# A change to a kernel

A Trainium2 kernel in raw Bass. Each change is traced through the code before it is run; then its result is given, and at the end why.

## The inputs

From the reference program:

~~~python
kernel_name = 'mk_xattn_ffn_d4_seqx_r8_7e9906'
~~~

The reference program's inputs, by name, type and shape:

~~~text
x: float32 [8, 128, 256]
ctx_2048: float32 [8, 128, 256]
L0_xattn_ln_w: float32 [256]
L0_xattn_ln_b: float32 [256]
L0_xattn_wq: float32 [2048, 256]
L0_xattn_wq_scale: float32 []
L0_xattn_q_in_scale: float32 [256]
L0_xattn_wqx: float32 [2048, 256]
L0_xattn_wqx_scale: float32 []
L0_xattn_qx_in_scale: float32 [256]
L0_xattn_wk: float32 [1024, 256]
L0_xattn_wk_scale: float32 []
L0_xattn_k_in_scale: float32 [256]
L0_xattn_wv: float32 [1024, 256]
L0_xattn_wv_scale: float32 []
L0_xattn_v_in_scale: float32 [256]
L0_xattn_w_kv_x: float32 [2048, 256]
L0_xattn_qln_w: float32 [128]
L0_xattn_qln_b: float32 [128]
L0_xattn_kln_w: float32 [128]
L0_xattn_kln_b: float32 [128]
L0_xattn_qxln_w: float32 [128]
L0_xattn_qxln_b: float32 [128]
L0_xattn_kxln_w: float32 [128]
L0_xattn_kxln_b: float32 [128]
L0_xattn_wproj: float32 [256, 4096]
L0_xattn_proj_w_scale: float32 []
L0_xattn_proj_in_scale: float32 []
L0_xattn_proj_smooth: float32 [4096]
L0_ffn_gate_weight: float32 [32, 256]
L0_ffn_gate_up_proj: float32 [32, 192, 256]
L0_ffn_down_proj: float32 [32, 256, 96]
L0_ffn_layer_alpha: float32 []
L1_xattn_q_w: float32 [256, 2048]
L1_xattn_q_b: float32 [2048]
L1_xattn_k_w: float32 [256, 2048]
L1_xattn_k_b: float32 [2048]
L1_xattn_v_w: float32 [256, 2048]
L1_xattn_v_b: float32 [2048]
L1_xattn_ki_w: float32 [256, 2048]
L1_xattn_ki_b: float32 [2048]
L1_xattn_vi_w: float32 [256, 2048]
L1_xattn_vi_b: float32 [2048]
L1_xattn_o_w: float32 [2048, 256]
L1_xattn_o_b: float32 [256]
L1_xattn_nq_s: float32 [2048]
L1_xattn_nkt_s: float32 [2048]
L1_xattn_nki_s: float32 [2048]
L1_ffn_Wr: float32 [256, 8]
L1_ffn_br: float32 [8]
L1_ffn_Wd: float32 [8, 256, 16]
L1_ffn_bd: float32 [8, 16]
L1_ffn_Wu: float32 [8, 16, 256]
L1_ffn_bu: float32 [8, 256]
L2_xattn_Wh: float32 [2, 128, 128]
L2_xattn_wg_w: float32 [256, 256]
L2_xattn_wo_w: float32 [256, 256]
L2_xattn_gn_gamma: float32 [256]
L2_xattn_gn_beta: float32 [256]
L2_ffn_w1: float32 [1024, 256]
L2_ffn_w2: float32 [256, 1024]
L3_xattn_Wq: float32 [256, 2048]
L3_xattn_Wk: float32 [256, 512]
L3_xattn_Wv: float32 [256, 512]
L3_xattn_Wo: float32 [2048, 256]
L3_xattn_q_norm_w: float32 [128]
L3_xattn_k_norm_w: float32 [128]
L3_ffn_gate_w: float32 [8, 256]
L3_ffn_w1: float32 [8, 256, 176]
L3_ffn_w2: float32 [8, 176, 256]
L3_ffn_w3: float32 [8, 256, 176]
L3_ffn_sw1: float32 [256, 176]
L3_ffn_sw2: float32 [176, 256]
L3_ffn_sw3: float32 [256, 176]
~~~

## The kernel

This version passes the check below. Parts that the changes do not touch are left out, as marked.

~~~python
from contextlib import ExitStack, contextmanager
import concourse.bass as bass
import numpy as np
from concourse import mybir
from concourse.alu_op_type import AluOpType as ALU
F32 = mybir.dt.float32
F32R = mybir.dt.float32r
BF16 = mybir.dt.bfloat16
U16 = mybir.dt.uint16
ACT = mybir.ActivationFunctionType
X = mybir.AxisListType.X
P = 128
TILES = 8
D = 256
KC = D // P
BANK = 512
HU = BANK // P
SCALE = float(P) ** -0.5
FP8_MAX = 448.0
FP8_MIN_NORMAL = 2.0 ** -6
ROUND_3_BITS = 1.5 * 2.0 ** 20
ROUND_INT = 1.5 * 2.0 ** 23
EARLY, FIRST_UP = 2, 3
# ... lines 24 to 44 stand in the diff
    return buf[:, bass.ds(t, 1), :].rearrange("p a n -> p (a n)")
def heads(bank):
    return bank[:, :].rearrange("p (h d) -> p h d", d=P)
def along(vec, n):
    return vec.unsqueeze(2).broadcast_to([P, vec.shape[1], n])
VECTORS = {
    "L0_xattn_ln_w": 2, "L0_xattn_ln_b": 2,
    "L0_xattn_q_in_scale": 2, "L0_xattn_qx_in_scale": 2, "L0_xattn_k_in_scale": 2, "L0_xattn_v_in_scale": 2,
    "L0_xattn_qln_w": 1, "L0_xattn_qln_b": 1, "L0_xattn_kln_w": 1, "L0_xattn_kln_b": 1,
    "L0_xattn_qxln_w": 1, "L0_xattn_qxln_b": 1, "L0_xattn_kxln_w": 1, "L0_xattn_kxln_b": 1,
    "L0_xattn_proj_smooth": 32,
    "L1_xattn_q_b": 16, "L1_xattn_ki_b": 16, "L1_xattn_nq_s": 16, "L1_xattn_nki_s": 16,
    "L1_ffn_bd": 1, "L2_xattn_gn_gamma": 2, "L2_xattn_gn_beta": 2,
    "L3_xattn_q_norm_w": 1, "L3_xattn_k_norm_w": 1,
}
SCALARS = ["L0_xattn_wq_scale", "L0_xattn_wqx_scale", "L0_xattn_wk_scale", "L0_xattn_wv_scale",
           "L0_xattn_proj_w_scale", "L0_xattn_proj_in_scale", "L0_ffn_layer_alpha"]
def column_starts():
    at, start = {}, 0
    for name, n in list(VECTORS.items()) + [(s, 1) for s in SCALARS]:
        at[name] = (start, n)
        start += n
    return at, start
COLUMNS, N_COLUMNS = column_starts()
class Resident:
    def __init__(self, mem):
        self.x = mem.sb("x", [TILES, D])
        self.ident = mem.sb("ident", [P])
        self.ones = mem.sb("ones", [P])
        self.minus_half = mem.sb("minus_half", [TILES])
        self.ident16 = mem.sb("ident16", [P], BF16)
        self.stats = mem.sb("token_stats", [TILES, 6])
        self.moments = mem.sb("token_moments", [TILES, 2])
        self.f_var = mem.sb("f_var", [TILES])
# ... lines 79 to 84 stand in the diff
        self.l3_xn_t = self.l3_q_rows = self.l3_squares = None
        self.l0_weights = mem.nc.dram_tensor("l0f_weights", (32, TILES * P), F32, kind="Internal").ap()
        self.l3_weights = mem.nc.dram_tensor("l3f_weights", (9, TILES * P), F32, kind="Internal").ap()
        self.wa = None
        self.wb = mem.sb("weights_b", [8192])
        self.banks = [mem.bank(f"bank{i}") for i in range(8)]
    def col(self, name, i=0, n=1):
        start = COLUMNS[name][0] + i
        return self.cols[:, start:start + n]
def view(region, start, *shape):
    n = int(np.prod(shape))
    part = region[:, start:start + n]
    if len(shape) == 2:
        part = part.rearrange("p (a b) -> p a b", b=shape[1])
    if len(shape) == 3:
        part = part.rearrange("p (a b c) -> p a b c", b=shape[1], c=shape[2])
    return part
def token_moments(v, res, src, tiles):
    v.drain()
    for i, t in enumerate(tiles):
        v.bn_stats(res.stats[:, i, :], tile_of(src, t))
    v.drain()
# ... lines 107 to 109 left out
def march(vts, steps, work):
    last = max(s for _, due in work for s in due)
    for g in range(vts * steps + last):
        for function, due in work:
            for k, s in enumerate(due):
                b, left = divmod(g - s, steps)
                if left == 0 and 0 <= b < vts:
                    function(b, k)
class Steady:
    def __init__(self, mem, name, per_tile, before=0):
        self.sem = mem.sem(name)
        self.per_tile, self.before = per_tile, before
    def at(self, b, count):
        return b * self.per_tile + count - self.before
    def wait(self, eng, value):
        if value > 0:
            eng.wait_ge(self.sem, value)
def layer0_attention(nc, top, res, w, before):
    PASSES, VTS = 2, 2 * TILES
    UNITS = [("k", 0), ("q", 0), ("k", 1), ("q", 1), ("v", 0), ("q", 2), ("v", 1), ("q", 3)]
    STEPS = len(UNITS)
    NORMED = [i for i, unit in enumerate(UNITS) if unit[0] != "v"]
    PLAIN = [i for i, unit in enumerate(UNITS) if unit[0] == "v"]
    QUERY = [i for i, unit in enumerate(UNITS) if unit[0] == "q"]
    NN, NV, NA = len(NORMED), len(PLAIN), len(QUERY)
# ... lines 135 to 141 stand in the diff
        wv = [mem.sb("wv_" + part, [KC, 1024], F32R) for part in ("high", "low")]
        wkx = mem.sb("wkx", [KC, 1024])
        wvx = mem.sb("wvx", [KC, 1024])
        raw_q, raw_p = view(res.wb, 0, KC, 2048), view(res.wb, 4096, 16, D)
        raw_kv = {"k": view(res.wb, 0, KC, 1024), "v": view(res.wb, 2048, KC, 1024)}
        ln_t = mem.sb("ln_t", [KC, TILES * P])
        work = mem.sb("work", [4, BANK])
        rows = work[:, :, :].rearrange("p a (b n) -> p (a b) n", n=D)
        norm_rows = work[:, 0:2, :]
        probs = work[:, 2:4, :]
        q_t = mem.sb("q_t", [BANK])
        k_t = mem.sb("k_t", [2, BANK])
        values = mem.sb("values", [2, BANK])
        probs_t = mem.sb("probs_t", [BANK])
        cat = mem.sb("cat", [2, BANK], F32R)
        squares = mem.sb("squares", [HU, P + 1])
        stepped = mem.sb("stepped", [BANK])
        xq = mem.sb("xq", [2, 3, KC, P], F32R)
        yq16 = mem.sb("yq16", [3 * D], BF16)
        mq16 = mem.sb("mq16", [3 * D], BF16)
        e16 = mem.sb("e16", [BANK], BF16)
# ... lines 163 to 208 left out
        projected = Steady(mem, "l0a_projected", STEPS)
# ... lines 210 to 237 left out
        def bank_of(b, i):
            return proj_bank[(b * STEPS + i) % 3]
        at_norm, at_plain, at_query = NORMED, PLAIN, QUERY
        def later(due, n):
            return [s + n for s in due]
        LAST_X = TILES - 1
        F_TILE = VTS - 1
        F_ROWS_TILE, F_ROWS = VTS - 2, [8, 11, 12]
# ... lines 246 to 248 left out
        def in_tile(tile, function, due):
            def at_step(b, k):
                if b == tile:
                    function(k)
            return at_step, due
# ... lines 254 to 263 left out
        block = mem.ctx.enter_context(nc.Block())
# ... lines 265 to 290 left out
        def _(pe):
# ... lines 292 to 300 left out
            def project(b, i):
                kind, u = UNITS[i]
                core = b >= TILES
                G = b * STEPS + i
                if G >= 3:
                    pb, pi = divmod(G - 3, STEPS)
# ... lines 307 to 384 left out
            def first_up(k):
                if k == 0:
                    norm_done.wait(pe, norm_done.at(VTS - 1, NN))
                    values_done.wait(pe, values_done.at(VTS - 1, NV))
                    turned_out.wait(pe, turned_out.at(VTS - 1, NN))
# ... lines 390 to 398 left out
            march(VTS, STEPS, [(turn_probs, later(at_query, 7)), (score, later(at_query, 4)),
                               (mix, later(at_query, 8)), in_tile(F_TILE, turn_first, F_TURN),
                               in_tile(F_TILE, first_up, F_UP), (project_out, later(at_query, 11)),
                               (turn, later(at_norm, 3)), (project, range(STEPS))])
        @block.vector
        def _(v):
# ... lines 405 to 484 left out
            def quantise(b, i):
                b += 1
                if b == VTS or i >= quant_parts(b):
# ... lines 488 to 512 left out
            def round_mixed(b, a):
# ... lines 514 to 552 left out
            march(VTS, STEPS, [(variance, later(at_norm, 1)), (row_inverse, later(at_query, 5)),
                               (row_max, later(at_query, 4)), (normalise, later(at_norm, 2)),
                               (add_to_x, [at_query[-1] + 11]), (swap_low, later(at_query, 3)),
                               (round_mixed, later(at_query, 8)), (prepare, range(STEPS)), (quantise, [4, 6, 8]),
                               in_tile(KV_TILE, centre_keys, KV_CENTRE), in_tile(KV_TILE, low_kv, KV_LOW),
                               in_tile(Q_TILE, centre_queries, Q_CENTRE),
                               in_tile(EARLY_TILE, quantise_early, EARLY_QUANT),
                               in_tile(F_ROWS_TILE, first_rows, F_ROWS)])
        @block.scalar
        def _(act):
# ... lines 563 to 566 left out
            for t in range(TILES):
                act.wait_ge(rows_turned, t + 1)
                for c in range(KC):
                    done = act.activation(ln_t[:, c, t * P:(t + 1) * P], proj_bank[t % 2][:, c * P:(c + 1) * P],
                                          ACT.Identity, scale=res.col("L0_xattn_ln_w", c), bias=res.col("L0_xattn_ln_b", c))
# ... lines 572 to 601 left out
            def scale_input(b, i):
                b += 1
                if b == VTS or i >= quant_parts(b):
# ... lines 605 to 622 left out
            def keep_turned(b, n):
# ... lines 624 to 626 left out
                if kind == "q":
                    scored.wait(act, scored.at(b, u))
                    act.activation(q_t[:], turn_bank[:], ACT.Identity, scale=q_affine[:, core, 0:1],
                                   bias=q_affine[:, core, 1:2]).then_inc(turned_out.sem, 1)
                else:
                    scored.wait(act, scored.at(b - 1, 2 * u + 2))
                    name = "kln" if core else "kxln"
                    act.activation(k_t[:, u, :], turn_bank[:], ACT.Identity, scale=res.col(f"L0_xattn_{name}_w"),
                                   bias=res.col(f"L0_xattn_{name}_b")).then_inc(turned_out.sem, 1)
            def exponentials(b, a):
# ... lines 637 to 640 left out
                for h in range(HU):
                    done = act.activation(probs[:, a % 2, h * P:(h + 1) * P], score_bank[:, h * P:(h + 1) * P],
                                          ACT.Exp, bias=neg_max[:, a, h:h + 1], accum_out=row_sum[:, a, h:h + 1])
# ... lines 644 to 676 left out
            march(VTS, STEPS, [(exponentials, later(at_query, 5)), (scale_probs, later(at_query, 6)), (scale_input, [1, 3, 7]),
                               (keep_values, later(at_plain, 1)), (keep_turned, later(at_norm, 3)),
                               (prepare, range(STEPS)), (keep_probs, later(at_query, 7)), (square, at_norm),
                               in_tile(KV_TILE, high_kv, KV_HIGH),
                               in_tile(EARLY_TILE, scale_early, EARLY_SCALE),
                               (swap_high, later(at_query, 2)), (swap_out_high, later(at_query, 11)),
                               in_tile(F_TILE, keep_first, F_TURN)])
            act.activation(q_t[:, 0:1], q_t[:, 0:1], ACT.Silu)
        @block.gpsimd
        def _(g):
# ... lines 687 to 696 left out
            def quantise(b, i):
                b += 1
                if b == VTS or i >= quant_parts(b):
                    return
                quant_split.wait(g, quant_split.at(b, i + 1))
                projected.wait(g, projected.at(b - 2, STEPS))
# ... lines 703 to 710 left out
            def rstd(b, n):
                m = b * NN + n
                var_ready.wait(g, m + 1)
                norm_done.wait(g, m - 1)
                g.tensor_tensor(head_rstd[:, m % 2, :], head_var[:, m % 2, :], res.minus_half[:, 0:HU], ALU.pow)\
                 .then_inc(rstd_ready.sem, 1)
            def round_mixed(b, a):
                cat_split.wait(g, cat_split.at(b, a + 1))
                projected_out.wait(g, projected_out.at(b, a - 1))
                round_to(y16[:], m16[:], cat[:, a % 2, :], BANK, mixed_taken.sem).then_inc(cat_done.sem, 1)
            def out_low(p, a, half):
                g.wait_ge(p_high, p * NA + a + 1)
                rows_of = slice(a * HU + 2 * half, a * HU + 2 * half + 2)
                done = g.tensor_tensor(wp[1][:, rows_of, :], raw_p[:, rows_of, :], wp[0][:, rows_of, :].bitcast(F32),
                                       ALU.subtract)
                if half:
                    done.then_inc(p_low, 1)
            def out_low_first(k):
                out_low(0, k // 2, k % 2)
            def out_low_second(k):
                out_low(1, k // 2, k % 2)
            def first_rstd(_):
# ... lines 733 to 739 stand in the diff
class Gate:
    def __init__(self, mem, res, name, n, weights, norm, bank):
        self.res, self.n, self.weights, self.norm, self.bank = res, n, weights, norm, bank
        self.logits = mem.sb(name + "_logits", [TILES, n])
        self.probs = mem.sb(name + "_probs", [TILES, n])
        self.work = [mem.sb(f"{name}_work{i}", [TILES, n]) for i in range(4)]
        self.row = [mem.sb(f"{name}_row{i}", [TILES]) for i in range(2)]
        self.top8 = mem.sb(name + "_top8", [TILES, 8])
        self.bias = None
        self.logits_made = mem.sem(name + "_logits_made")
        self.shifted = mem.sem(name + "_shifted")
        self.exp_done = mem.sem(name + "_exp_done")
    def view(self):
        return self.bank[:, 0:TILES * self.n].rearrange("p (t e) -> p t e", e=self.n)
    def tensor(self, pe):
        for t in range(TILES):
            for c in range(KC):
                mm = pe.matmul(self.view()[:, t, :], self.norm.out[:, c, t * P:(t + 1) * P], self.weights[:, c, :],
                               start=(c == 0), stop=(c == KC - 1))
        mm.then_inc(self.logits_made, 1)
    def scalar(self, a):
        a.wait_ge(self.shifted, 1)
        a.activation(self.probs[:], self.logits[:], ACT.Exp).then_inc(self.exp_done, 1)
    def softmax(self, v, bias=None):
        v.wait_ge(self.logits_made, 1)
        logits = self.view()
        if bias is not None:
            row, number = bias
# ... lines 768 to 806 left out
        v.drain()
        v.tensor_tensor(scratch, first, self.probs[:], ALU.mult)
        v.drain()
        return scratch
def layer0_experts(nc, top, res, w, bias, before):
    E, NCH, INTER = 32, 24, 96
    HALVES, HALF = 2, 4 * P
    NF = HALVES * NCH
    LAG = 10
    DEEP = LAG + 1
    RING = 3
    PIECES = 4
    TAU = 0.05
    ROWS = [2, 3]
    LOGITS, KEPT = [0, 11], [1, 11]
    SHIFT, SHARE, MEMBERS, SCALED, FALLBACK, ACTIVE, SPLIT = ([min(s + 1, 6), s + 12] for s in range(7))
    TURN_WEIGHTS = [8, 19]
    PAIRS = [9, 10]
    NEXT_ROWS, NEXT = [NCH + LAG + 3, NCH + LAG + 4], [NCH + LAG + 5, NCH + LAG + 6]
    LATE = 4
    def once(steps, function):
        def at_step(b, _):
# ... lines 829 to 835 stand in the diff
        weight_t = mem.sb("weight_t", [TILES * P])
        spread = mem.sb("spread", [RING, HALF])
        silu = mem.sb("silu", [2, HALF])
        product = mem.sb("product", [DEEP, HALF])
        hidden = mem.sb("hidden", [2, HALF])
        var = mem.sb("var", [LATE])
        rstd = mem.sb("rstd", [LATE])
        logits = mem.sb("logits", [4, E])
        probs = mem.sb("probs", [4, E])
        member, share, scaled, active = (mem.sb("gate_" + n, [4, E]) for n in ("member", "share", "scaled", "active"))
        row = [mem.sb(f"gate_row{i}", [4]) for i in range(2)]
        top8 = mem.sb("gate_top8", [4, 8])
        weights_out = mem.sem("l0f_weights_out")
        up_loaded = [mem.sem(f"l0f_up_loaded{i}") for i in range(PIECES)]
        var_ready = mem.sem("l0f_var_ready")
        rstd_ready = mem.sem("l0f_rstd_ready")
        rows_ready = mem.sem("l0f_rows_ready")
        rows_turned = mem.sem("l0f_rows_turned")
        xn_ready = mem.sem("l0f_xn_ready")
        logits_made = mem.sem("l0f_logits_made")
        logits_kept = mem.sem("l0f_logits_kept")
        shifted = mem.sem("l0f_shifted")
# ... lines 858 to 875 left out
        block = mem.ctx.enter_context(nc.Block())
# ... lines 877 to 884 left out
        def _(pe):
# ... lines 886 to 950 left out
            march(NF, 1, [(once(LOGITS, gate_logits), [0]), (up_products, [0]), (once(TURN_WEIGHTS, turn_weights), [0]),
# ... lines 952 to 954 left out
            pe.wait_ge(bias.ctx_loaded, 16)
            pe.wait_ge(res.loaded["l1_w_k"], 16)
            for u in range(EARLY_KEYS):
                key_products(pe, res, bias.ctx_pairs[:, 0, :, :], u, res.banks[u]).then_inc(bias.keys_made, 1)
        @block.scalar
        def _(act):
# ... lines 961 to 1003 left out
            march(NF, 1, [(silu_of, [0]), (once(KEPT, keep_logits), [0]), (once(SHIFT, exponentials), [0]),
# ... lines 1005 to 1007 left out
        def _(v):
            def token_rows(tiles):
                for t in tiles:
                    v.tensor_scalar(rows[:, t, :], res.x[:, LATE + t, :], res.moments[:, LATE + t, 0:1], rstd[:, t:t + 1],
# ... lines 1012 to 1108 left out
            def next_rows(p):
# ... lines 1110 to 1112 left out
                for t in (2 * p, 2 * p + 1):
                    v.tensor_scalar(rows[:, t, :], res.x[:, t, :], res.moments[:, t, 0:1], rstd[:, t:t + 1],
                                    ALU.subtract, ALU.mult).then_inc(next_rows_ready, 1)
            v.tensor_scalar(var[:], res.moments[:, LATE:, 1], 1e-5, None, ALU.add).then_inc(var_ready, 1)
            march(NF, 1, [(weigh, [LAG]), (multiply, [0]), (once(SHIFT, shift_logits), [0]),
# ... lines 1118 to 1123 left out
        def _(g):
            g.wait_ge(var_ready, 1)
            g.tensor_tensor(rstd[:], var[:], res.minus_half[:, 0:LATE], ALU.pow).then_inc(rstd_ready, 1)
            g.wait_ge(next_var_ready, 1)
            g.wait_ge(rows_ready, LATE)
            g.tensor_tensor(rstd[:], var[:], res.minus_half[:, 0:LATE], ALU.pow).then_inc(next_rstd_ready, 1)
# ... lines 1130 to 1135 left out
class BiasRows:
    def __init__(self, mem):
        self.rows = {k: mem.sb("bias_" + k, [n])[:, :] for k, n in (("v", 16 * P), ("o", D))}
        self.ctx_pairs = mem.sb("ctx_pairs", [TILES // 2, KC, 2 * P])
        self.loaded = mem.sem("bias_loaded")
        self.ctx_loaded = mem.sem("ctx_pairs_loaded")
        self.keys_made = mem.sem("bias_keys_made")
    def load(self, sp, w):
        sp.dma_start(self.ctx_pairs[:], w["ctx_pairs"]).then_inc(self.ctx_loaded, 16)
        for k, name in (("v", "L1_xattn_vi_b"), ("o", "L1_xattn_o_b")):
            sp.dma_start(self.rows[k], w[name].broadcast_to([P, self.rows[k].shape[1]])).then_inc(self.loaded, 16)
def layer1_attention(nc, top, res, w, bias, before):
    EPS, PAIR = 1e-6, 2 * P
    PAIRS, GROUPS, NU, NA, HALF = TILES // 2, 4, 8, 8, 4 * P
    PERIODS = PAIRS + 1
    STEPS = 24
    KQ_RING, V_RING = 6, 5
    KEYS = [0, 1, 2, 3, 8, 9, 12, 13]
    QUERIES = [4, 5, 6, 7, 10, 11, 14, 15]
    VALUES = [16, 17, 18, 19, 20, 21, 22, 23]
    SCORE = [3 * j for j in range(NA)]
    KEY_SUM, KEY_SPREAD, QUERY_SUM = [16], [19], [18]
    LAST_OUT = SCORE[-1] + 7
    RING = 3
    def later(due, n):
        return [s + n for s in due]
    ring_units = sorted([(s, 1, ("k", u)) for u, s in enumerate(KEYS)] + [(s, 1, ("q", u)) for u, s in enumerate(QUERIES)]
                        + [(s, 1, ("v", u)) for u, s in enumerate(VALUES)]
                        + [(KEY_SUM[0], 0, ("ks", 0)), (KEY_SPREAD[0], 0, ("kb", 0)), (QUERY_SUM[0], 0, ("qs", 0))])
    ring_units = [unit for _, _, unit in ring_units]
    NR = len(ring_units)
    L3_KEYS, L3_TURNED = ([3 * t + i for t in range(TILES)] for i in (0, 5))
    L2_KEYS = [LAST_OUT - 1 + n for n in range(4)]
    F_TILES = TILES - 2
# ... lines 1170 to 1176 stand in the diff
        values = mem.sb("values", [V_RING, 2, BANK])
        work = mem.sb("work", [4, BANK])
        probs, probs_t = work[:, 0:2, :], work[:, 2:4, :]
        rows = work[:, :, :].rearrange("p a (b n) -> p (a b) n", n=D)
        mixed_t = mem.sb("mixed_t", [2, BANK])
        squares = mem.sb("squares", [2, BANK])
        k_total = mem.sb("k_total", [2, PAIR])
        q_total = mem.sb("q_total", [2, PAIR])
        k_spread = view(res.wb, 4880, PAIR)
        diag = view(res.wb, 5136, 2, P)
        norm_w = mem.sb("norm_w", [16])
        k_var = mem.sb("k_var", [2])
        k_rstd = mem.sb("k_rstd", [2])
        q_var = mem.sb("q_var", [2])
        q_rstd = mem.sb("q_rstd", [2])
        q_scale = mem.sb("q_scale", [2, 2])
        neg_max = mem.sb("neg_max", [NA, HU])
        exp_bias = mem.sb("exp_bias", [NA, HU])
        row_sum = mem.sb("row_sum", [NA, HU])
        row_inv = mem.sb("row_inv", [NA, HU])
        l3_squares = view(res.wb, 5392, HU, P + 1)
# ... lines 1198 to 1201 left out
        ctx_t = bias.ctx_pairs
# ... lines 1203 to 1236 left out
        LATE = 4
# ... lines 1238 to 1290 left out
        block = mem.ctx.enter_context(nc.Block())
# ... lines 1292 to 1299 left out
        def _(pe):
# ... lines 1301 to 1435 left out
            march(PERIODS, STEPS, [(score, SCORE), (mix, later(SCORE, 6)), (turn_probs, later(SCORE, 4)),
# ... lines 1437 to 1439 left out
                                   (project_out, later(SCORE, 7)), (project_l2_keys, L2_KEYS),
                                   (once(turn_late), LATE_TURN)])
        @block.vector
        def _(v):
# ... lines 1444 to 1447 left out
            v.wait_ge(bias.loaded, 32)
# ... lines 1449 to 1455 left out
            def keep_heads(kind, buf, p, u):
                if p == PAIRS:
                    return
                if ring_place(p, kind, u) < EARLY_KEYS:
                    v.wait_ge(bias.keys_made, u + 1)
# ... lines 1461 to 1471 left out
            def keep_values(p, u):
# ... lines 1473 to 1479 left out
                v.tensor_tensor(v_slot(p, g, tt), ring_bank(p, "v", u)[:], bias.rows["v"][:, g * BANK:(g + 1) * BANK],
# ... lines 1481 to 1549 left out
            def add_to_x(period, _):
# ... lines 1551 to 1555 left out
                v.tensor_tensor(xt, xt, bias.rows["o"].unsqueeze(1).broadcast_to([P, 2, D]), ALU.add)
# ... lines 1557 to 1571 left out
            march(PERIODS, STEPS, [(row_max, SCORE), (steady_inverse, later(SCORE, 2)), (key_variance, later(KEY_SUM, 0)),
                                   (f_variance, [STEPS - 8]), (f_row, [STEPS - 6 + t for t in range(F_TILES)]),
                                   (make_diag, later(KEY_SUM, 2)), (query_variance, QUERY_SUM),
                                   (query_scale, later(QUERY_SUM, 2)), (keep_keys, KEYS), (keep_queries, QUERIES),
                                   (keep_values, VALUES), (normalise_keys, [20, 21, 22, 23]),
                                   (last_inverse, SCORE), (l3_variance, L3_KEYS), (keep_l3_keys, L3_TURNED),
                                   (normalise_l3_rows, later(L3_KEYS, 1)), (once(late_rows), LATE_ROWS),
                                   (add_to_x, [SCORE[-1] + 8])])
        @block.scalar
        def _(act):
# ... lines 1582 to 1614 left out
            def exponentials(period, j):
# ... lines 1616 to 1621 left out
                for h in range(HU):
                    done = act.activation(probs[:, j % 2, h * P:(h + 1) * P], score_bank[j % 2][:, h * P:(h + 1) * P],
                                          ACT.Exp, scale=q_scale[:, p % 2, tt:tt + 1], bias=exp_bias[:, j, h:h + 1],
# ... lines 1625 to 1646 left out
            march(PERIODS, STEPS, [(keep_mixed, later(SCORE, 6)), (exponentials, SCORE), (keep_probs, later(SCORE, 4)),
# ... lines 1648 to 1651 left out
        def _(g):
# ... lines 1653 to 1699 left out
            march(PERIODS, STEPS, [(steady_scale, later(SCORE, 2)), (last_scale, SCORE), (f_token_rstd, [STEPS - 8]), (key_rstd, later(KEY_SUM, 1)),
                                   (query_rstd, later(QUERY_SUM, 1)), (add_keys, KEYS), (add_queries, QUERIES),
                                   (l3_key_rstd, L3_KEYS)])
def layer3(nc, top, res, w, out):
    EPS = 1e-6
    NA, STEPS = 4, 8
    UNIT = [0, 2, 4, 6]
    NORM = [5]
    E, WIDTH, HALVES, HALF = 8, 176, 2, 4 * P
    TOTAL, RING = (E + 1) * WIDTH, 4
    CHUNKS = [(c, min(P, TOTAL - c)) for c in range(0, TOTAL, P)]
    NCH = len(CHUNKS)
    NF = HALVES * NCH
    SIDE = P // 2
    FIRST_UP = TILES * STEPS - 1
    DOWN, DEEP = 7, 8
    VTS = (FIRST_UP + NF + DOWN) // STEPS + 1
    F_VAR = [(t + 2) * STEPS + 1 for t in range(TILES - 2)] + [65, 69]
    F_ROWS = [(t + 2) * STEPS + 3 for t in range(TILES - 2)] + [66, 70]
    F_TURN = [(t + 2) * STEPS + 4 for t in range(TILES - 2)] + [67, 71]
    LOGITS = [F_TURN[4], 72]
    SHIFT, SHARE, FIRST, SECOND, SPLIT = [53, 72], [54, 73], [55, 73], [56, 74], [57, 74]
    TURN_WEIGHTS = [SPLIT[0] + 1, 75]
    ADD = [FIRST_UP + NCH - 1 + DOWN]
    LAST = NF - DOWN
# ... lines 1725 to 1731 stand in the diff
        q_t = mem.sb("q_t", [2, BANK])
        probs = mem.sb("probs", [2, BANK])
        probs_t = mem.sb("probs_t", [2, BANK])
        mixed_t = mem.sb("mixed_t", [2, BANK])
        stats = mem.sb("stats", [6])
        moments = mem.sb("moments", [2, 2])
        token_var = mem.sb("token_var", [2])
        token_rstd = mem.sb("token_rstd", [2])
        q_var = mem.sb("q_var", [2, HU])
        q_scale = mem.sb("q_scale", [NA, HU])
        neg_max = mem.sb("neg_max", [2, HU])
        exp_bias = mem.sb("exp_bias", [2, HU])
        row_sum = mem.sb("row_sum", [2, HU])
        row_inv = mem.sb("row_inv", [2, HU])
        f_xn_t = mem.sb("f_xn_t", [KC, TILES * P])
        f_rows = mem.sb("f_rows", [2, D])
        f_moments = mem.sb("f_moments", [TILES, 2])
        f_var = mem.sb("f_var", [2])
        f_rstd = mem.sb("f_rstd", [2])
        weight = mem.sb("weight", [4, E + 1])
        weight_t = mem.sb("weight_t", [TILES * P])
# ... lines 1753 to 1824 left out
        def chunk_at(b, k):
            n = b * STEPS + k - FIRST_UP
# ... lines 1827 to 1832 left out
        def once(steps, function):
            def at_step(b, k):
                if b * STEPS + k in steps:
                    function(steps.index(b * STEPS + k))
            return at_step
        every = range(STEPS)
        block = mem.ctx.enter_context(nc.Block())
# ... lines 1840 to 1864 left out
        def _(pe):
# ... lines 1866 to 2009 left out
            march(VTS, STEPS, [(attention(score, 2), later(UNIT, 2)), (attention(turn_probs, 1), later(UNIT, 4)),
                               (attention(turn, 2), later(UNIT, 1)), (attention(mix), later(UNIT, 5)),
                               (attention(project, NA), UNIT), (once(F_TURN, f_turn_rows), every),
                               (once(LOGITS, gate_logits), every), (once(TURN_WEIGHTS, turn_weights), every),
                               (attention(turn_rows), NORM), (attention(project_out), later(UNIT, 6)),
                               (up_products, every), (down_products, later(every, DOWN))])
# ... lines 2016 to 2022 left out
        def _(v):
# ... lines 2024 to 2156 left out
            march(VTS, STEPS, [(attention(row_max), later(UNIT, 2)), (attention(later_queries), later(UNIT, 1)),
# ... lines 2158 to 2161 left out
                               (attention(row_inverse), later(UNIT, 2)),
                               (attention(variance, 1), UNIT), (attention(token_variance), [1]),
                               (attention(token_rows), [3]), (attention(add_to_x), [UNIT[-1] + 7]),
                               (once(F_VAR, f_variance), every), (once(F_ROWS, f_token_rows), every),
                               (multiply, later(every, 1)),
# ... lines 2167 to 2170 left out
        def _(act):
# ... lines 2172 to 2183 left out
            def exponentials(b, a):
# ... lines 2185 to 2187 left out
                for h in range(HU):
                    done = act.activation(probs[:, a % 2, h * P:(h + 1) * P], score_bank[a % 2][:, h * P:(h + 1) * P],
                                          ACT.Exp, scale=q_scale[:, a, h:h + 1], bias=exp_bias[:, a % 2, h:h + 1],
# ... lines 2191 to 2222 left out
            march(VTS, STEPS, [(attention(keep_probs), later(UNIT, 4)), (attention(exponentials), later(UNIT, 2)),
                               (attention(square, 2), UNIT), (once(LOGITS, keep_logits), every),
                               (once(TURN_WEIGHTS, keep_weights), every), (once(F_TURN, keep_f_xn), every),
                               (attention(keep_xn), NORM), (attention(keep_mixed), later(UNIT, 5)),
                               (once(SHIFT, gate_exponentials), every), (silu_of, every)])
        @block.gpsimd
        def _(g):
# ... lines 2230 to 2252 left out
            march(VTS, STEPS, [(attention(scale_probs), later(UNIT, 2)), (attention(query_scale), UNIT),
                               (attention(token_rstd_of), [2]), (once(F_VAR, f_token_rstd), every)])
class TernaryWeights:
    EPS = 1e-5
    def __init__(self, mem, res):
        self.res = res
        self.flat = [res.wa[:, 4096:6144], res.wa[:, 6144:8192]]
        self.ternary = [mem.sb(f"ternary{i}", [2048], BF16) for i in range(2)]
        self.sum = mem.sb("w_sum", [2])
        self.mean = mem.sb("w_mean", [2])
        self.inv_rms = mem.sb("w_inv_rms", [2])
        self.rms = mem.sb("w_rms", [2])
        self.summed = mem.sem("w_summed")
        self.mean_made = mem.sem("w_mean_made")
        self.mean_ready = mem.sem("w_mean_ready")
        self.rms_ready = mem.sem("w_rms_ready")
    def sum_squares(self, act, squares):
        for i, key in enumerate(("l2_w1", "l2_w2")):
            act.wait_ge(self.res.loaded[key], 16)
            if i == 1:
                act.wait_ge(self.summed, 1)
            act.activation(squares, self.flat[i], ACT.Square, accum_out=self.sum[:, i:i + 1]).then_inc(self.summed, 1)
    def add_partitions(self, pe, bank):
        pe.wait_ge(self.summed, 2)
        pe.matmul(bank[:, 0:2], self.res.ones[:], self.sum[:], start=True, stop=True).then_inc(self.mean_made, 1)
    def mean_square(self, v, bank):
        v.wait_ge(self.mean_made, 1)
        v.tensor_scalar(self.mean[:], bank[:, 0:2], 1.0 / (1024 * D), self.EPS, ALU.mult, ALU.max)\
         .then_inc(self.mean_ready, 1)
    def inverse_rms(self, g):
        g.wait_ge(self.mean_ready, 1)
        g.tensor_tensor(self.inv_rms[:], self.mean[:], self.res.minus_half[:, 0:2], ALU.pow).then_inc(self.rms_ready, 1)
    def root(self, v):
        v.wait_ge(self.rms_ready, 1)
        v.reciprocal(self.rms[:], self.inv_rms[:])
    def round(self, eng, scratch, i):
        eng.tensor_scalar(scratch, self.flat[i], self.inv_rms[:, i:i + 1], ROUND_INT, ALU.mult, ALU.add)
        eng.drain()
        eng.tensor_scalar(scratch, scratch, ROUND_INT, 1.0, ALU.subtract, ALU.min)
        eng.drain()
        eng.tensor_scalar(self.ternary[i][:], scratch, -1.0, None, ALU.max)
        eng.drain()
def layer1_adapters_to_layer2(nc, top, res, w, ternary, loads, late_loads):
    E, ANNEALED = 8, 3.0 * (1.0 - 1 / 625)
    GN_EPS = 0.001
    T_EPS, F = 1e-5, 1024
    Q_EPS = 1e-6
    FC = F // P
# ... lines 2301 to 2307 stand in the diff
        rows, xn_t = view(res.wa, 16384, TILES, D), view(res.wa, 22528, KC, TILES * P)
        select = mem.sb("select", [P])
        up_bias = mem.sb("up_bias", [D])
        route_bias = mem.sb("route_bias", [E])
        f_var, f_rstd, LAST = res.f_var, res.f_rstd, slice(TILES - 2, TILES)
        token_var = mem.sb("token_var", [TILES])
        token_rstd = mem.sb("token_rstd", [TILES])
        q_t = mem.sb("q_t", [2, TILES * P])
        values = mem.sb("values", [2, TILES * P])
        mask = mem.sb("mask", [2, P])
        mask_floor = mem.sb("mask_floor", [2, P])
        mixed = view(res.wa, 8192, TILES, D)
        gates_t = mem.sb("gates_t", [KC, TILES * P])
        gated_t = mem.sb("gated_t", [2, KC, WIDE])
        stats = mem.sb("stats", [TILES, 6])
        moments = mem.sb("moments", [TILES, 2])
        var = mem.sb("var", [TILES])
        rstd = mem.sb("rstd", [TILES])
        neg_mean = mem.sb("neg_mean", [TILES])
        offset = mem.sb("offset", [TILES])
        in_rows = view(res.wa, 16384, TILES, D)
        in_var = mem.sb("in_var", [TILES])
# ... lines 2330 to 2349 left out
        cleared = mem.sem("mid_cleared")
# ... lines 2351 to 2417 left out
        w1 = ternary.ternary[0][:, :].rearrange("p (c n) -> p c n", n=F)
        w2 = ternary.ternary[1][:, :].rearrange("p (c n) -> p c n", n=D)
# ... lines 2420 to 2425 left out
        block = mem.ctx.enter_context(nc.Block())
# ... lines 2427 to 2443 left out
        def _(pe):
# ... lines 2445 to 2555 left out
            def scores(p):
                pe.wait_ge(q_kept, p + 1)
                if p == 0:
                    pe.wait_ge(ternary.mean_ready, 1)
# ... lines 2560 to 2684 left out
            ternary.add_partitions(pe, score_bank)
# ... lines 2686 to 2743 left out
        def _(act):
# ... lines 2745 to 2754 left out
            for h in range(HALVES):
                act.wait_ge(down_made, h + 1)
                act.activation(relu[:, h, :], wide_banks[h][:], ACT.Relu, bias=res.col("L1_ffn_bd")).then_inc(relu_done, 1)
# ... lines 2758 to 2765 left out
            ternary.sum_squares(act, squares)
# ... lines 2767 to 2777 left out
            def norm_mix(p):
                act.wait_ge(rstd_ready, p + 1)
                for i in range(2):
                    t = 2 * p + i
                    done = act.activation(mixed[:, t, :], mix_banks[p][:, i * D:(i + 1) * D], ACT.Identity,
                                          bias=offset[:, t:t + 1], scale=rstd[:, t:t + 1])
                done.then_inc(mix_normed, 1)
            def shift(p):
# ... lines 2786 to 2788 left out
                for c in range(KC):
                    done = act.activation(gated_t[:, p % 2, c, :], turn_banks[p % 2][:, c * WIDE:(c + 1) * WIDE], ACT.Identity,
                                          bias=res.col("L2_xattn_gn_beta", c), scale=res.col("L2_xattn_gn_gamma", c))
# ... lines 2792 to 2807 left out
            def scale_act(t):
                act.wait_ge(act_inv_ready, t + 1)
                act.activation(act_rows[t % 4], act_rows[t % 4], ACT.Identity, bias=magic[:],
# ... lines 2811 to 2861 left out
        def _(v):
# ... lines 2863 to 2882 left out
            gate.softmax(v, bias=(route_bias[:], ANNEALED))
# ... lines 2884 to 2890 left out
            for p in range(PAIRS + 1):
# ... lines 2892 to 2895 left out
                if p == 1:
                    ternary.mean_square(v, score_bank)
            ternary.root(v)
            ternary.round(v, squares, 0)
            ternary.round(v, squares, 1)
# ... lines 2901 to 2932 left out
            def round_in(p):
# ... lines 2934 to 2942 left out
                v.tensor_scalar(in_scale[:, pair], in_step[:, pair], ternary.rms[:, 0:1], None, ALU.mult)
# ... lines 2944 to 2950 left out
            def scale_of_act(t):
# ... lines 2952 to 2958 left out
                v.tensor_scalar(act_scale[:, t:t + 1], act_step[:, t:t + 1], ternary.rms[:, 1:2], None, ALU.mult)
# ... lines 2960 to 3019 left out
        def _(g):
# ... lines 3021 to 3030 left out
            ternary.inverse_rms(g)
            for p in range(PAIRS):
                pair = slice(2 * p, 2 * p + 2)
                g.wait_ge(var_ready, p + 1)
                g.tensor_tensor(rstd[:, pair], var[:, pair], res.minus_half[:, pair], ALU.pow)
                g.drain()
                g.tensor_tensor(offset[:, pair], neg_mean[:, pair], rstd[:, pair], ALU.mult)\
# ... lines 3038 to 3059 left out
    part = res.wa if region == "a" else res.wb
    res.place.update({n: view(part, start, *shape) for n, (r, start, shape) in PLACES.items() if r == region})
def loader(res, w, *names):
    def issue(sp):
        for n in names:
            sp.dma_start(res.place[n], w[n]).then_inc(res.loaded[n], 16)
    return issue
def build(nc, w, out, phases):
    with ExitStack() as ctx:
        top = Memory(nc, ctx)
        res = Resident(top)
        res.loaded = {n: top.sem(n + "_loaded") for n in PLACES}
        res.place = {}
        place_all(res, "b")
        res.first_xn_t, res.first_up = view(res.wb, 6400, KC, 4 * P), view(res.wb, 7424, KC, FIRST_UP * P)
        if phases >= 1:
            def expert_loads(sp):
                loader(res, w, "l0_route", "l0_e_gate")(sp)
                sp.dma_start(res.first_up[:], w["l0_e_up"][:, :, 0:FIRST_UP * P]).then_inc(res.first_up_loaded, 16)
            layer0_attention(nc, top, res, w, expert_loads)
        res.wa = top.sb("weights_a", [24576])
        place_all(res, "a")
# ... lines 3082 to 3088 stand in the diff
            if phases >= 2:
                layer0_experts(nc, top, res, w, bias, early_loads)
            if phases >= 3:
                layer1_attention(nc, top, res, w, bias,
                                 loader(res, w, "l1_w_o", "l1_f_down", "l1_f_up", "l1_route", "l2_heads"))
# ... lines 3094 to 3100 stand in the diff
                                          [loader(res, w, *names) for names in (("l3_e_gate_up",), ("l3_w_o",),
# ... lines 3102 to 3107 stand in the diff
        matrix = np.concatenate([matrix, np.zeros((short, matrix.shape[1]), matrix.dtype)])
    return matrix.reshape(-1, P, matrix.shape[1]).transpose(1, 0, 2)
def pad_rows(matrix):
    return np.concatenate([matrix, np.zeros((P - matrix.shape[0], matrix.shape[1]), matrix.dtype)])
def selector(n, width):
    return np.tile(np.repeat(np.eye(n, dtype=np.float32), width, axis=1), (3, 1))
def lay_out(i):
    a = {}
    a["x"] = i["x"].transpose(1, 0, 2)
    a["ident"] = np.eye(P, dtype=np.float32)
    a["rank"] = np.broadcast_to(np.arange(32, 0, -1, dtype=np.float32), (P, 32))
    a["ctx_t"] = i["ctx_2048"].reshape(TILES, P, KC, P).transpose(0, 3, 2, 1)
    a["columns"] = np.concatenate([i[n].reshape(-1, P).T for n in VECTORS]
                                  + [np.broadcast_to(i[n].reshape(1, 1), (P, 1)) for n in SCALARS], axis=1)
    a["ctx_pairs"] = i["ctx_2048"].reshape(TILES // 2, 2 * P, KC, P).transpose(3, 0, 2, 1)
    a["l0_w_k"] = by_partition(i["L0_xattn_wk"].T)
    a["l0_w_v"] = by_partition(i["L0_xattn_wv"].T)
    a["l0_w_q"] = by_partition(i["L0_xattn_wq"].T)
    a["l0_w_qx"] = by_partition(i["L0_xattn_wqx"].T)
    a["l0_w_kx"], a["l0_w_vx"] = (by_partition(half.T) for half in np.split(i["L0_xattn_w_kv_x"], 2))
    proj = by_partition(i["L0_xattn_wproj"].T)
    a["l0_w_proj"], a["l0_w_proj_x"] = proj[:, :16], proj[:, 16:]
# ... lines 3130 to 3182 left out
~~~

## The check

Each version is built for the chip and then run in the instruction-level simulator with its race detector on. The run must end, and the outputs must be finite and agree with the reference within bounds. A version can fail by a data race, a semaphore race, a deadlock, NaN or inf, wrong values, a read of memory that it has not written, or a refusal by the build. The simulator fills memory that was never written with NaN and refuses most reads of bytes that still belong to an earlier tile.

## Change 1, to the kernel above

~~~diff
--- before.py
+++ after.py
@@ -24,21 +24,24 @@
 EARLY_KEYS = 3
 EARLY_QUERIES = 2
 class Memory:
-    def __init__(self, nc, ctx, phase="all"):
-        self.nc, self.ctx, self.phase = nc, ctx, phase
+    def __init__(self, nc, ctx, phase="all", given_back=()):
+        self.nc, self.ctx, self.phase, self.given_back = nc, ctx, phase, given_back
     def sb(self, name, shape, dtype=F32):
         return self.ctx.enter_context(self.nc.sbuf_tensor(f"{self.phase}_{name}", [P] + list(shape), dtype))
     def bank(self, name):
         return self.ctx.enter_context(self.nc.psum_tensor(name, [P, BANK], F32))
     def sem(self, name):
-        return self.nc.alloc_semaphore(name=name)
+        num = next(n for n in self.nc.free_semaphores if n not in self.given_back)
+        return self.nc.alloc_semaphore(name=name, num=num)
 @contextmanager
-def phase_memory(nc, name):
+def phase_memory(nc, name, given_back):
     held = nc.snapshot_sems()
     with ExitStack() as ctx:
-        yield Memory(nc, ctx, name)
-    nc.clear_and_free_semaphores(nc.allocated_since(held))
-    nc.all_engine_barrier()
+        yield Memory(nc, ctx, name, given_back)
+    used = nc.allocated_since(held)
+    assert not set(used) & set(given_back)
+    given_back[:] = used
+    nc.clear_and_free_semaphores(used)
 def tile_of(buf, t):
     if isinstance(t, int):
         return buf[:, t, :]
@@ -79,6 +82,7 @@
         self.f_rstd = mem.sb("f_rstd", [TILES])
         self.rank = mem.sb("rank", [32])
         self.cols = mem.sb("cols", [N_COLUMNS])
+        self.given_back = []
         self.first_xn_t = self.first_up = None
         self.first_up_loaded = mem.sem("first_up_loaded")
         self.first_up_made = mem.sem("first_up_made")
@@ -135,7 +139,7 @@
     BATCH = 4
     WHICH = {"q": 0, "k": 1, "v": 2}
     EPS = 1e-5
-    with phase_memory(nc, "l0a") as mem:
+    with phase_memory(nc, "l0a", res.given_back) as mem:
         wq = [mem.sb("wq_" + part, [KC, 2048], F32R) for part in ("high", "low")]
         wp = [mem.sb("wp_" + part, [16, D], F32R) for part in ("high", "low")]
         wk = [mem.sb("wk_" + part, [KC, 1024], F32R) for part in ("high", "low")]
@@ -733,7 +737,7 @@
                 g.wait_ge(f_var_ready, 1)
                 g.tensor_tensor(f_rstd[:], f_var[:], res.minus_half[:, 0:4], ALU.pow).then_inc(f_rstd_ready, 1)
             quantise(-1, 0)
-            march(VTS, STEPS, [(round_mixed, later(at_query, 9)), in_tile(F_ROWS_TILE, first_rstd, F_ROWS[0:1]), (rstd, later(at_norm, 1)),
+            march(VTS, STEPS, [(round_mixed, later(at_query, 9)), (rstd, later(at_norm, 1)), in_tile(F_ROWS_TILE, first_rstd, F_ROWS[0:1]),
                                in_tile(0, out_low_first, OUT_LOW), (quantise, [4, 6, 8]),
                                in_tile(EARLY_TILE, quantise_early, EARLY_QUANT),
                                in_tile(LAST_X, out_low_second, later(OUT_LOW, QUERY[0] + 11))])
@@ -829,7 +833,7 @@
             if b in steps:
                 function(steps.index(b))
         return at_step
-    with phase_memory(nc, "l0f") as mem:
+    with phase_memory(nc, "l0f", res.given_back) as mem:
         xn_t = [res.first_xn_t, mem.sb("xn_t", [KC, HALF])]
         rows = mem.sb("rows", [LATE, D])
         weight = mem.sb("weight", [4, E])
@@ -1170,7 +1174,7 @@
     last_units = [unit for _, unit in sorted([(s, ("k3", t)) for t, s in enumerate(L3_KEYS)]
                                              + [(s, ("t3", t)) for t, s in enumerate(L3_TURNED)]
                                              + [(s, ("k2", n)) for n, s in enumerate(L2_KEYS)])]
-    with phase_memory(nc, "l1a") as mem:
+    with phase_memory(nc, "l1a", res.given_back) as mem:
         xn_t = [res.first_xn_t, mem.sb("xn_t", [KC, 4 * P])]
         k_t = view(res.wa, 0, KQ_RING, HU, PAIR)
         q_t = view(res.wa, KQ_RING * HU * PAIR, KQ_RING, HU, PAIR)
@@ -1725,7 +1729,7 @@
     LAST_TILES = [(0, 1), (2, 3)]
     def later(due, n):
         return [s + n for s in due]
-    with phase_memory(nc, "l3a") as mem:
+    with phase_memory(nc, "l3a", res.given_back) as mem:
         keys, values = res.l3_keys, res.l3_values
         rows = mem.sb("rows", [2, D])
         xn_t, q_rows, squares = res.l3_xn_t, res.l3_q_rows, res.l3_squares
@@ -2301,7 +2305,7 @@
     HALVES, HALF, PAIRS, WIDE = 2, 4 * P, TILES // 2, 2 * P
     NEXT_MOMENTS, NEXT_ROWS, NEXT_XN, NEXT_KEEP = 3, 4, 5, 7
     NEXT_TURN, NEXT_PROJECT, NEXT_QUERIES = 6, [7, 11], 9
-    with phase_memory(nc, "mid") as mem:
+    with phase_memory(nc, "mid", res.given_back) as mem:
         f_xn_t, f_rows, k_t = view(res.wb, 0, KC, TILES * P), res.f_rows, res.l2_keys
         relu, hidden, weight_t = (view(res.wb, start, HALVES, HALF) for start in (5120, 2048, 3072))
         squares = res.wa[:, 8192:10240]
@@ -3082,7 +3086,7 @@
         res.l2_keys, res.f_rows = view(res.wb, 6144, 2, TILES * P), view(res.wa, 10240, TILES, D)
         res.l3_keys, res.l3_values = view(res.wa, 12288, TILES, BANK), view(res.wa, 18432, TILES, BANK)
         with ExitStack() as two_phases:
-            bias = BiasRows(Memory(nc, two_phases))
+            bias = BiasRows(Memory(nc, two_phases, given_back=res.given_back))
             def early_loads(sp):
                 loader(res, w, "l0_e_down", "l1_w_q", "l1_w_k", "l1_w_v")(sp)
                 bias.load(sp, w)
@@ -3094,7 +3098,7 @@
         res.l3_squares = top.sb("l3_squares", [HU, P + 1])
         with ExitStack() as three_phases:
             res.l3_xn_t, res.l3_q_rows = view(res.wb, 6400, 2, KC, P), view(res.wb, 6912, 2, BANK)
-            ternary = TernaryWeights(Memory(nc, three_phases), res)
+            ternary = TernaryWeights(Memory(nc, three_phases, given_back=res.given_back), res)
             if phases >= 5:
                 layer1_adapters_to_layer2(nc, top, res, w, ternary,
                                           loader(res, w, "l2_ctx_t", "l2_w1", "l2_w2", "l2_gate", "l2_decay", "l2_out"),
@@ -3102,6 +3106,7 @@
                                                                                 ("l3_w_q", "l3_route"), ("l3_e_down",))])
         if phases >= 7:
             layer3(nc, top, res, w, out)
+        nc.all_engine_barrier()
 def by_partition(matrix):
     short = -matrix.shape[0] % P
     if short:
~~~

### Trace

1. The diff, in order.
- `Memory` gains `given_back`. `sem` picks the first number in `nc.free_semaphores` that is not in `given_back`.
- `phase_memory` takes the shared list, asserts that `used` and `given_back` are disjoint, stores `used` in the list and clears it. The `nc.all_engine_barrier()` after the clear is gone.
- `Resident` gets `self.given_back = []`.
- The l0a, l0f, l1a, l3a and mid phases pass `res.given_back`.
- In l0a's gpsimd march, `rstd` now stands before `first_rstd`.
- The memories of `BiasRows` and `TernaryWeights` take the same list.
- One `nc.all_engine_barrier()` comes at the end of `build`.
No SBUF size, PSUM bank, shape or operand changes.

2. What did the removed barrier order? It stood after `clear_and_free_semaphores`. Without it, one engine can still be clearing phase N's numbers while the other four run phase N+1. A phase N+1 increment could land on a number about to be cleared, or phase N+1 could touch memory that phase N still uses.

3. Memory first. `block = mem.ctx.enter_context(nc.Block())` sits on the phase's ExitStack and is entered after the tensors, so it exits first, before the clear. In the version that passes, the clear follows that exit with no printed barrier of its own. For that clear to be ordered after every wait of the phase, the block's exit or the start of the clear must join the engines. Neither body is printed. That join comes before the removed barrier and is untouched, so phase N+1's first writes into reused SBUF and the banks still follow phase N's accesses. The clear itself touches no SBUF.

4. Semaphores, with the list run by hand. Let T be the top numbers.
- l0a: `given_back` is []. It takes set A, asserts A against the empty list, stores A, and clears and frees A.
- `BiasRows`: its `Memory` holds the same list object, and `given_back[:] = used` mutates in place, so it sees A. It takes B outside A.
- l0f: `held` is snapshotted after B. It takes C outside A, T and B. At its exit, `used` is C and is disjoint from A, so the assertion holds. The list becomes C, and C is cleared.
- l1a: excludes C and may take A. Is the clear of A ordered before l1a's increments? That clear was issued before l0f's instructions on the clearing engine, and l0f's closing join comes after it. Every engine passes that join before l1a, so A reads zero and stays so.
- l1a ends: the list becomes its set E. `TernaryWeights` takes F outside E.
- mid excludes E and may take C. C was cleared before l1a's closing join.
- l3a excludes mid's set and may take E, whose clear precedes mid's join.
Each reused number has a full phase between its clear and its next use.

5. Was the list object copied anywhere? `Memory.__init__` stores the reference. `phase_memory` passes `given_back` itself, and `self.given_back = []` is created once. `sem` reads it while the phase is open, when it still holds the previous phase's set, because the assignment comes after the ExitStack closes. So the exclusion is live at each allocation.

6. `top = Memory(nc, ctx)` has `given_back=()`. Could a `top.sem` call take a number whose clear is still pending? The printed calls are `first_up_loaded` and `first_up_made` (through `mem` in `Resident`) and `res.loaded`, all before l0a, when nothing has been freed. The later `top.sb("weights_a")` and `top.sb("l3_squares")` take no semaphore. The layer functions receive `top`, and their left-out lines could call it. Such a number would be in `allocated_since(held)` and trip the new assertion if it came from the list. No printed line does so.

7. Does the count fit? The Trainium skill gives 256 hardware semaphores per NeuronCore, of which some are reserved. Two neighbouring phases, the top ones, bias and ternary must now fit together. `PLACES` names about 25. The printed l0f declarations show 4 for `up_loaded` and about ten more, with 18 lines left out. mid's list is mostly left out. 70 each for two phases with 50 held would come to 190. The exact sum cannot be formed. Exhaustion would surface as StopIteration at build, which is a residual risk.

8. Is a clear of scattered numbers acceptable? E may be A plus numbers beyond C, so it is not contiguous. The body of `clear_and_free_semaphores` is not shown. It takes a collection of numbers, and nothing printed requires a single range.

9. The last clear is l3a's. The added barrier at the end of `build` follows `layer3`, so all engines join after that clear. `phases >= 7` runs it.

10. The swap on gpsimd. VTS is 16 and STEPS 8. NORMED is [0,1,2,3,5,7], so `rstd` is due at [1,2,3,4,6,8]. `first_rstd` is due at tile 14, offset 8, which is g = 120. At g = 120, `rstd(14, 5)` is also due with m = 14*6+5 = 89. At the first trips, g = 1 runs `rstd(0,0)` without `first_rstd`, and a middle step such as g = 65 likewise. Only g = 120 is reordered.

11. Can the new order deadlock at g = 120? `rstd` waits for `var_ready` >= 90 and `norm_done` >= 88. The 90th variance is `variance(14,5)`, first in vector's march at g = 120. The 88th normalise is k = 3 of tile 14, at offset 5, g = 117. Neither is placed after `first_rows`, which stands last in vector's list at g = 120, 123 and 124. `first_rstd` then waits for `f_var_ready`, expected from `first_rows` at k = 0, whose body is left out. The dependent rows come at g = 123, and vector's `normalise(14,5)` at g = 121 needs `rstd`, not `first_rstd`. The new order frees that normalise sooner. At the last trip, `rstd(15,5)` at g = 128 has no partner.

12. Does the swap create a data race? `rstd` writes `head_rstd[:, 1, :]` from `head_var[:, 1, :]`. `first_rstd` writes `f_rstd` from `f_var`. These are different tensors, and both instructions read vector's output rather than each other's. The Trainium skill warns that consecutive Pool instructions do not synchronise the Q7 cores; here neither reads or writes the other's output. Each has its own wait and increment.

13. Weighing. No certain fault was found. The riskiest access is an increment in phase N+1 beside the pending clear of phase N; `if n not in self.given_back` closes it, and the join closing phase N+1 covers reuse in N+2. What remains is the unseen semaphore count and hidden `top.sem` calls, both of which would be build refusals. The forecast is a pass.

Verdict before the run: it passes the check (chance of passing: 85 in 100).

### Result

The version passed the check. It also gave the right result on a Trainium2 chip.

## Why change 1 passed

A near version failed with a semaphore race:

~~~text
SemaphoreRace: SP (I-7961) increments semaphore 128:ctx_pairs_loaded from 0 to 16 but is not ordered after Pool (I-7949), which cleared it: on hardware the increment may land before that and be discarded.
~~~

From that version to this one:

~~~diff
--- before.py
+++ after.py
@@ -3087,5 +3087,5 @@
         res.l3_keys, res.l3_values = view(res.wa, 12288, TILES, BANK), view(res.wa, 18432, TILES, BANK)
         with ExitStack() as two_phases:
-            bias = BiasRows(Memory(nc, two_phases))
+            bias = BiasRows(Memory(nc, two_phases, given_back=res.given_back))
             def early_loads(sp):
                 loader(res, w, "l0_e_down", "l1_w_q", "l1_w_k", "l1_w_v")(sp)
@@ -3099,5 +3099,5 @@
         with ExitStack() as three_phases:
             res.l3_xn_t, res.l3_q_rows = view(res.wb, 6400, 2, KC, P), view(res.wb, 6912, 2, BANK)
-            ternary = TernaryWeights(Memory(nc, three_phases), res)
+            ternary = TernaryWeights(Memory(nc, three_phases, given_back=res.given_back), res)
             if phases >= 5:
                 layer1_adapters_to_layer2(nc, top, res, w, ternary,
~~~

The place most likely to break is a semaphore taken just after the phase that freed it. `phase_memory` still ends with `nc.clear_and_free_semaphores(used)`, but the `nc.all_engine_barrier()` after it is gone. Pool may therefore still be clearing l0a's numbers while SP starts l0f's loads.

`sem` prevents this by taking a number only `if n not in self.given_back`, and `given_back[:] = used` refreshes the one shared list. `BiasRows` does not get its memory from `phase_memory`, so it needs `given_back=res.given_back` passed to it. Its DMAs are issued by `early_loads` inside l0f.

The near version left that argument out. `ctx_pairs_loaded` took semaphore 128. The message says that SP (I-7961) increments it from 0 to 16 without being ordered after Pool (I-7949), which cleared it, and that hardware may discard the increment. `TernaryWeights` had the same omission after l1a, but the message does not name it.

Numbers cleared after one phase come back one phase later. By then the intervening phase's closing join, likely in the block's exit or the clear routine, has ordered them; neither body is printed. The rule on an unordered clear comes from the message, and the exclusion comes from the code. `nc.all_engine_barrier()` at the end of `build` covers the last clear.

The trace in hindsight. The forecast was right. Step 4 decided it by following `BiasRows` and `TernaryWeights` as well as the phases; step 5 confirmed that the list is shared. The counts in steps 10 to 12 recount correctly: g = 120, m = 89, waits of 90 and 88, slot 1. Steps 3 and 4 infer a join from the block's exit or the clear, which are not printed. Step 7's "about 25" and 70 per phase are guesses, since `PLACES` is not printed; the printed loaders name 22. Step 11 rests on the left-out body of `first_rows`. The pass settles the doubts about the semaphore count, hidden `top.sem` calls and scattered clears for this build. The right result on the chip is one run.

To carry over. When the barrier after a semaphore clear is removed, list every allocator that can draw a freed number before the next join, including memories made outside the phase helper, and check that each one excludes the numbers just cleared.
